# A change to a kernel

A Trainium2 kernel in Tile. Each change is traced through the code before it is run; then its result is given, and at the end why.

## The inputs

The reference program's inputs, by name, type and shape:

~~~text
x: float32 [6250, 256]
src: int32 [100000]
dst: int32 [100000]
edge_weight: float32 [100000]
L0_gnn_eps: float32 [1]
L0_gnn_W1: float32 [256, 256]
L0_gnn_b1: float32 [256]
L0_gnn_g1: float32 [256]
L0_gnn_be1: float32 [256]
L0_gnn_W2: float32 [256, 256]
L0_gnn_b2: float32 [256]
L0_gnn_g2: float32 [256]
L0_gnn_be2: float32 [256]
L0_ffn_Wr: float32 [256, 8]
L0_ffn_br: float32 [8]
L0_ffn_ln_g: float32 [8, 256]
L0_ffn_ln_b: float32 [8, 256]
L0_ffn_W1: float32 [8, 256, 1024]
L0_ffn_b1: float32 [8, 1024]
L0_ffn_W2: float32 [8, 1024, 256]
L0_ffn_b2: float32 [8, 256]
L1_gnn_c1_w1: float32 [256, 256]
L1_gnn_c1_b1: float32 [256]
L1_gnn_c1_w2: float32 [256, 256]
L1_gnn_c1_b2: float32 [256]
L1_gnn_c1_g: float32 [256]
L1_gnn_c1_b: float32 [256]
L1_gnn_bn1_g: float32 [256]
L1_gnn_bn1_b: float32 [256]
L1_gnn_c2_w1: float32 [256, 256]
L1_gnn_c2_b1: float32 [256]
L1_gnn_c2_w2: float32 [256, 256]
L1_gnn_c2_b2: float32 [256]
L1_gnn_c2_g: float32 [256]
L1_gnn_c2_b: float32 [256]
L1_gnn_bn2_g: float32 [256]
L1_gnn_bn2_b: float32 [256]
L1_ffn_sW1: float32 [256, 256]
L1_ffn_sb1: float32 [256]
L1_ffn_sW2: float32 [256, 128]
L1_ffn_sb2: float32 [128]
L1_ffn_sW3: float32 [128, 256]
L1_ffn_sb3: float32 [256]
L1_ffn_eW1: float32 [4, 256, 128]
L1_ffn_eb1: float32 [4, 128]
L1_ffn_eW2: float32 [4, 128, 64]
L1_ffn_eb2: float32 [4, 64]
L1_ffn_eW3: float32 [4, 64, 256]
L1_ffn_eb3: float32 [4, 256]
L1_ffn_gW: float32 [256, 4]
L1_ffn_gb: float32 [4]
~~~

## The kernel

This version passes the check below.

~~~python
from contextlib import ExitStack
import concourse.bass as bass
import concourse.tile as tile
from concourse import mybir
from concourse._compat import with_exitstack
F32 = mybir.dt.float32
I32 = mybir.dt.int32
AF = mybir.ActivationFunctionType
OP = mybir.AluOpType
AX = mybir.AxisListType
PSUM = bass.MemoryType.PSUM
P = 128
N = 6250
D = 256
KD = D // P
E = 100000
NT = (N + P - 1) // P
TG = 7
NG = NT // TG
BT = 4
TB = BT * P
SB = 2
NACC = 4
NROW = 6400
EC = E // P
ER = E - EC * P
NC = EC + (1 if ER else 0)
EG = 46
X0 = 8
H0 = 1024
X1 = 4
BNC = 250
EPS = 1e-5
VECS = [
    ("L0_gnn_b1", 2), ("L0_gnn_g1", 2), ("L0_gnn_be1", 2),
    ("L0_gnn_b2", 2), ("L0_gnn_g2", 2), ("L0_gnn_be2", 2),
    ("L1_gnn_c1_b2", 2), ("L1_gnn_c1_g", 2), ("L1_gnn_c1_b", 2),
    ("L1_gnn_bn1_g", 2), ("L1_gnn_bn1_b", 2),
    ("L1_gnn_c2_b2", 2), ("L1_gnn_c2_g", 2), ("L1_gnn_c2_b", 2),
    ("L1_gnn_bn2_g", 2), ("L1_gnn_bn2_b", 2),
    ("L0_ffn_ln_g", 2 * X0), ("L0_ffn_ln_b", 2 * X0), ("L0_ffn_b1", 8 * X0),
    ("L1_ffn_sb1", 2), ("L1_ffn_sb2", 1), ("L1_ffn_eb1", X1),
]
VAT, NV = {}, 0
for _n, _k in VECS:
    VAT[_n] = NV
    NV += _k
def rows_of(t):
    return min(P, N - t * P)
@with_exitstack
def gnn_ffn_kernel(ctx: ExitStack, tc: tile.TileContext, a: dict, out: bass.AP):
    nc = tc.nc
    def dram(name, rows):
        return nc.dram_tensor(name, (rows, D), F32, kind="Internal").ap()
    tables = [dram(f"table{i}", N) for i in range(3)]
    accs = [[dram(f"acc{i}_{k}", NROW) for k in range(NACC)] for i in range(3)]
    const = ctx.enter_context(tc.tile_pool(name="const", bufs=1))
    big = ctx.enter_context(tc.tile_pool(name="big", bufs=1))
    small = ctx.enter_context(tc.tile_pool(name="small", bufs=3))
    X = big.tile([P, NT, D], F32, name="X")
    A = big.tile([P, KD, N], F32, name="A")
    def load_edges(ap, name, dt):
        t = const.tile([P, NC], dt, name=name)
        if ER:
            nc.gpsimd.memset(t[:, EC:], 0)
        nc.sync.dma_start(t[:, :EC], ap[:EC * P].rearrange("(p c) -> p c", p=P))
        if ER:
            nc.sync.dma_start(t[:ER, EC:], ap[EC * P:].rearrange("(p c) -> p c", c=1))
        return t
    def load_groups(g):
        t0, t1 = g * TG, (g + 1) * TG
        full = [t for t in range(t0, t1) if rows_of(t) == P]
        nc.sync.dma_start(X[:, t0:t0 + len(full), :],
                          a["x"][t0 * P:(t0 + len(full)) * P].rearrange("(t p) d -> p t d", p=P))
        for t in range(t0 + len(full), t1):
            nc.sync.dma_start(X[:rows_of(t), t, :], a["x"][t * P:t * P + rows_of(t)])
    def store_group(table, src, g):
        t0, t1 = g * TG, (g + 1) * TG
        full = [t for t in range(t0, t1) if rows_of(t) == P]
        nc.sync.dma_start(table[t0 * P:(t0 + len(full)) * P].rearrange("(t p) d -> p t d", p=P),
                          src[:, :len(full), :])
        for t in range(t0 + len(full), t1):
            nc.sync.dma_start(table[t * P:t * P + rows_of(t)], src[:rows_of(t), t - t0, :])
    load_groups(0)
    s_i = load_edges(a["src"], "s_i", I32)
    d_i = load_edges(a["dst"], "d_i", I32)
    for g in range(1, NG):
        load_groups(g)
    w_e = load_edges(a["edge_weight"], "w_e", F32)
    vec = const.tile([P, NV], F32, name="vec")
    nc.sync.dma_start(vec, a["vecs"])
    def v(name, k=0):
        return vec[:, VAT[name] + k:VAT[name] + k + 1]
    jp = const.tile([P, P], I32, name="jp")
    nc.gpsimd.iota(jp, pattern=[[1, P]], base=0, channel_multiplier=-1)
    ident = const.tile([P, P], F32, name="ident")
    nc.vector.tensor_scalar(ident, jp, 0.0, None, op0=OP.is_equal)
    before = const.tile([P, P], F32, name="before")
    nc.vector.tensor_scalar(before, jp, 0.0, None, op0=OP.is_lt)
    spare_i = const.tile([P, 1], I32, name="spare_i")
    nc.gpsimd.iota(spare_i, pattern=[[1, 1]], base=N, channel_multiplier=1)
    spare = const.tile([P, 1], F32, name="spare")
    nc.vector.tensor_copy(spare, spare_i)
    ones = const.tile([1, P], F32, name="ones")
    nc.gpsimd.memset(ones, 1.0)
    eps_c = const.tile([P, 1], F32, name="eps_c")
    nc.gpsimd.memset(eps_c, EPS)
    zero = const.tile([P, D], F32, name="zero")
    nc.gpsimd.memset(zero, 0.0)
    geps = const.tile([P, 1], F32, name="geps")
    e_ap = a["L0_gnn_eps"]
    nc.sync.dma_start(geps, bass.AP(tensor=e_ap.tensor, offset=e_ap.offset, ap=[[0, P], [1, 1]]))
    nc.vector.tensor_scalar(geps, geps, 1.0, None, op0=OP.add)
    t_f = const.tile([P, NC], F32, name="t_f")
    idx = const.tile([P, NC], I32, name="idx")
    def clear(i, src, first=0, t0=0, t1=NROW // P):
        for k in range(first, NACC):
            nc.sync.dma_start(accs[i][k].rearrange("(p t) d -> p t d", p=P)[:, t0:t1, :],
                              src[:, None, :].to_broadcast([P, t1 - t0, D]))
    def weight(pool, name, shape, src, **kw):
        t = pool.tile(shape, F32, name=name, **kw)
        nc.sync.dma_start(t, src)
        return t
    def square(pool, name):
        return weight(pool, name, [P, KD, D], a[name].rearrange("(k p) m -> p k m", p=P))
    def row(pool, name):
        n = a[name].shape[0]
        return weight(pool, name, [1, n], a[name].rearrange("(o n) -> o n", o=1))
    def ln_stats(tiles):
        n = len(tiles)
        mv = small.tile([P, TG, 2], F32, name="ln_mv")
        if any(t.shape[0] < P for t in tiles):
            nc.vector.memset(mv, 1.0)
        for i, t in enumerate(tiles):
            r = t.shape[0]
            st = small.tile([P, 6], F32, name="ln_st")
            nc.vector.bn_stats(st[:r], t)
            nc.vector.bn_aggr(mv[:r, i, :], st[:r])
        rstd = small.tile([P, TG], F32, name="ln_rstd")
        nc.scalar.activation(rstd[:, :n], mv[:, :n, 1], AF.Sqrt, bias=eps_c)
        nc.vector.reciprocal(rstd[:, :n], rstd[:, :n])
        return mv, rstd
    def ln_apply(dst, src, mv, rstd, i):
        r = src.shape[0]
        nc.vector.tensor_scalar(dst, src, mv[:r, i, 0:1], rstd[:r, i:i + 1],
                                op0=OP.subtract, op1=OP.mult)
    def x_tiles(g):
        return [X[:rows_of(t), t, :] for t in range(g * TG, (g + 1) * TG)]
    def to_features(psum, dst, src):
        r = src.shape[0]
        tp = psum.tile([P, KD, P], F32, name="tp")
        for k in range(KD):
            nc.tensor.transpose(tp[:, k, :r], src[:, k * P:(k + 1) * P], ident[:r, :r])
        nc.scalar.copy(dst, tp[:, :, :r])
    def bn_coeffs(Z, gamma, beta, k):
        st = small.tile([P, N // BNC, 6], F32, name="bn_st", bufs=2)
        for i in range(N // BNC):
            nc.vector.bn_stats(st[:, i, :], Z[:, k, i * BNC:(i + 1) * BNC])
        mv = small.tile([P, 2], F32, name="bn_mv")
        nc.vector.bn_aggr(mv, st.rearrange("p c s -> p (c s)"))
        sc = small.tile([P, 1], F32, name="bn_sc")
        nc.scalar.activation(sc, mv[:, 1:2], AF.Sqrt, bias=eps_c)
        nc.vector.reciprocal(sc, sc)
        nc.vector.tensor_tensor(sc, sc, gamma, OP.mult)
        sh = small.tile([P, 1], F32, name="bn_sh")
        nc.vector.tensor_tensor(sh, mv[:, 0:1], sc, OP.mult)
        nc.vector.tensor_tensor(sh, beta, sh, OP.subtract)
        return sc, sh
    def pieces(step):
        return [(n0, min(step, N - n0)) for n0 in range(0, N, step)]
    def bn_relu(Z, g, b, residual=None):
        for k in range(KD):
            sc, sh = bn_coeffs(Z, v(g, k), v(b, k), k)
            for n0, n in pieces(3 * TB):
                z = Z[:, k, n0:n0 + n]
                if residual is None:
                    nc.scalar.activation(z, z, AF.Relu, bias=sh, scale=sc)
                else:
                    nc.vector.scalar_tensor_tensor(z, z, sc, residual[:, k, n0:n0 + n],
                                                   op0=OP.mult, op1=OP.add)
                    nc.scalar.activation(z, z, AF.Relu, bias=sh)
    def add_bias(dst, ps, bias, turn):
        if turn % 2:
            nc.vector.tensor_scalar(dst, ps, bias, None, op0=OP.add)
        else:
            nc.scalar.activation(dst, ps, AF.Identity, bias=bias)
    def dense(psum, W, rhs, dst, bias, n):
        for m in range(KD):
            ps = psum.tile([P, TB], F32, name="dense")
            for k in range(KD):
                nc.tensor.matmul(ps[:, :n], W[:, k, m * P:(m + 1) * P], rhs(k),
                                 start=(k == 0), stop=(k == KD - 1))
            add_bias(dst(m), ps[:, :n], v(bias, m), m)
    def first_of_equals(c0, c1, psum, work):
        n = c1 - c0
        ct = work.tile([P, EG], F32, name="ct")
        for q0 in range(c0, c1, 4):
            qs = range(q0, min(q0 + 4, c1))
            pt = psum.tile([P, 4, P], F32, name="pt")
            for c in qs:
                nc.tensor.transpose(pt[:, c - q0, :], t_f[:, c:c + 1].to_broadcast([P, P]), ident)
            for c in qs:
                scr = work.tile([P, P], F32, name="scr")
                nc.vector.scalar_tensor_tensor(scr, pt[:, c - q0, :], t_f[:, c:c + 1], before,
                                               op0=OP.is_equal, op1=OP.mult,
                                               accum_out=ct[:, c - c0:c - c0 + 1])
        off = work.tile([P, EG], F32, name="off")
        tf = t_f[:, c0:c1]
        nc.vector.tensor_scalar(off[:, :n], tf, float(N), None, op0=OP.is_ge)
        nc.vector.tensor_tensor(ct[:, :n], ct[:, :n], off[:, :n], OP.add)
        nc.vector.tensor_scalar(ct[:, :n], ct[:, :n], 0.0, None, op0=OP.is_gt)
        nc.vector.tensor_scalar(off[:, :n], tf, spare, -1.0, op0=OP.subtract, op1=OP.mult)
        nc.vector.tensor_tensor(off[:, :n], off[:, :n], ct[:, :n], OP.mult)
        nc.vector.tensor_tensor(idx[:, c0:c1], off[:, :n], tf, OP.add)
    def edge_pass(i, source, target=None):
        prepare = target is not None
        if prepare:
            nc.vector.tensor_copy(t_f, target)
        with tc.tile_pool(name=f"eg{i}", bufs=10) as gp, tc.tile_pool(name=f"ew{i}", bufs=4) as wp, \
                tc.tile_pool(name=f"ept{i}", bufs=3, space=PSUM) as ptp, \
                tc.tile_pool(name=f"epm{i}", bufs=4, space=PSUM) as pmp:
            if prepare:
                first_of_equals(0, min(EG, NC), ptp, wp)
            for e0 in range(0, NC, EG):
                e1 = min(NC, e0 + EG)
                if i + 1 < len(accs):
                    z = wp.tile([P, D], F32, name="z")
                    nc.vector.memset(z, 0.0)
                    step = -(-(NROW // P) * EG // NC)
                    z0 = e0 // EG * step
                    if z0 < NROW // P:
                        clear(i + 1, z, t0=z0, t1=min(z0 + step, NROW // P))
                if prepare and e1 < NC:
                    first_of_equals(e1, min(e1 + EG, NC), ptp, wp)
                for q0 in range(e0, e1, 4):
                    pt = ptp.tile([P, 4, P], F32, name="pt")
                    for c in range(q0, min(q0 + 4, e1)):
                        r = P if c < EC else ER
                        g = gp.tile([P, D], F32, name="g")
                        nc.gpsimd.indirect_dma_start(
                            out=g[:r], out_offset=None, in_=tables[i],
                            in_offset=bass.IndirectOffsetOnAxis(ap=source[:r, c:c + 1], axis=0))
                        nc.tensor.transpose(pt[:r, c - q0, :r], t_f[:r, c:c + 1].to_broadcast([r, r]),
                                            ident[:r, :r])
                        sw = wp.tile([P, P], F32, name="sw")
                        nc.vector.tensor_scalar(sw[:r, :r], pt[:r, c - q0, :r], t_f[:r, c:c + 1],
                                                w_e[:r, c:c + 1], op0=OP.is_equal, op1=OP.mult)
                        pm = pmp.tile([P, D], F32, name="pm")
                        nc.tensor.matmul(pm[:r], sw[:r, :r], g[:r], start=True, stop=True)
                        m = gp.tile([P, D], F32, name="m")
                        nc.scalar.copy(m[:r], pm[:r])
                        nc.gpsimd.indirect_dma_start(
                            out=accs[i][c % NACC],
                            out_offset=bass.IndirectOffsetOnAxis(ap=idx[:r, c:c + 1], axis=0),
                            in_=m[:r], in_offset=None, compute_op=OP.add)
    def sums_dense(i, W, Z, bias):
        with tc.tile_pool(name=f"sd{i}", bufs=2) as sp, \
                tc.tile_pool(name=f"sdt{i}", bufs=3, space=PSUM) as tpp, \
                tc.tile_pool(name=f"sdp{i}", bufs=4, space=PSUM) as pp:
            for n0, n in pieces(TB):
                hT = sp.tile([P, KD, TB], F32, name="hT")
                for c0 in range(0, n, SB * P):
                    q = min(SB, (n - c0 + P - 1) // P)
                    cn = min(n - c0, q * P)
                    r0 = n0 + c0
                    parts = []
                    for k in range(NACC):
                        s = sp.tile([P, SB, D], F32, name=f"s{k}")
                        nc.sync.dma_start(
                            s[:, :q, :],
                            accs[i][k][r0:r0 + q * P].rearrange("(t p) d -> p t d", p=P))
                        parts.append(s)
                    for x, y in ((0, 1), (2, 3), (0, 2)):
                        nc.vector.tensor_tensor(parts[x][:, :q, :], parts[x][:, :q, :],
                                                parts[y][:, :q, :], OP.add)
                    tp = tpp.tile([P, KD, SB * P], F32, name="tp")
                    for k in range(KD):
                        for t in range(q):
                            nc.tensor.transpose(tp[:, k, t * P:(t + 1) * P],
                                                parts[0][:, t, k * P:(k + 1) * P], ident)
                    nc.scalar.copy(hT[:, :, c0:c0 + cn], tp[:, :, :cn])
                dense(pp, W, lambda k: hT[:, k, :n], lambda m: Z[:, m, n0:n0 + n], bias, n)
    def add_back(Z, name):
        with tc.tile_pool(name=name, bufs=3, space=PSUM) as pp:
            for t in range(NT):
                r = rows_of(t)
                ps = pp.tile([P, D], F32, name="back")
                for k in range(KD):
                    nc.tensor.transpose(ps[:r, k * P:(k + 1) * P], Z[:, k, t * P:t * P + r], ident)
                nc.vector.tensor_tensor(X[:r, t, :], X[:r, t, :], ps[:r], OP.add)
    def softmax(T, n):
        mx = small.tile([P, NT], F32, name="sm_mx", bufs=1)
        nc.vector.tensor_reduce(mx, T, AX.X, OP.max)
        nc.vector.tensor_tensor(T, T, mx[:, :, None].to_broadcast([P, NT, n]), OP.subtract)
        nc.scalar.activation(T, T, AF.Exp)
        nc.vector.tensor_reduce(mx, T, AX.X, OP.add)
        nc.vector.reciprocal(mx, mx)
        nc.vector.tensor_tensor(T, T, mx[:, :, None].to_broadcast([P, NT, n]), OP.mult)
    def top2(pool, T, n):
        rank = pool.tile([P, NT, n], F32, name="rank")
        nc.vector.memset(rank, 0.0)
        gt = pool.tile([P, NT, n], F32, name="gt")
        for j in range(n):
            one = T[:, :, j:j + 1]
            nc.vector.tensor_tensor(gt[:, :, :j + 1], one.to_broadcast([P, NT, j + 1]),
                                    T[:, :, :j + 1], OP.is_gt)
            if j + 1 < n:
                nc.vector.tensor_tensor(gt[:, :, j + 1:], one.to_broadcast([P, NT, n - j - 1]),
                                        T[:, :, j + 1:], OP.is_ge)
            nc.vector.tensor_tensor(rank, rank, gt, OP.add)
        nc.vector.tensor_scalar(rank, rank, 2.0, None, op0=OP.is_lt)
        return rank
    def normalize(T, sel, n):
        nc.vector.tensor_tensor(T, T, sel, OP.mult)
        sm = small.tile([P, NT], F32, name="nm_sm", bufs=1)
        nc.vector.tensor_reduce(sm, T, AX.X, OP.add)
        nc.vector.reciprocal(sm, sm)
        nc.vector.tensor_tensor(T, T, sm[:, :, None].to_broadcast([P, NT, n]), OP.mult)
    with tc.tile_pool(name="ln0", bufs=2) as lp:
        for g in range(NG):
            mv, rstd = ln_stats(x_tiles(g))
            xn = lp.tile([P, TG, D], F32, name="xn")
            own = lp.tile([P, TG, D], F32, name="own")
            for i, x in enumerate(x_tiles(g)):
                r = x.shape[0]
                ln_apply(xn[:r, i, :], x, mv, rstd, i)
                nc.scalar.activation(own[:r, i, :], xn[:r, i, :], AF.Copy, scale=geps[:r])
            store_group(tables[0], xn, g)
            store_group(accs[0][0], own, g)
        clear(0, zero, first=1)
        rest = NROW - N
        nc.sync.dma_start(accs[0][0][N:N + P], zero)
        nc.sync.dma_start(accs[0][0][N + P:NROW], zero[:rest - P])
    edge_pass(0, d_i, s_i)
    with tc.tile_pool(name="b0", bufs=1) as bp:
        w01, w02 = square(bp, "L0_gnn_W1"), square(bp, "L0_gnn_W2")
        B = bp.tile([P, KD, N], F32, name="B")
        sums_dense(0, w01, A, "L0_gnn_b1")
        bn_relu(A, "L0_gnn_g1", "L0_gnn_be1")
        with tc.tile_pool(name="g0p", bufs=4, space=PSUM) as pp:
            for n0, n in pieces(TB):
                dense(pp, w02, lambda k: A[:, k, n0:n0 + n], lambda m: B[:, m, n0:n0 + n],
                      "L0_gnn_b2", n)
        bn_relu(B, "L0_gnn_g2", "L0_gnn_be2")
        add_back(B, "back0")
    with tc.tile_pool(name="f0c", bufs=1) as fc, tc.tile_pool(name="f0w", bufs=2) as fw:
        wr = weight(fc, "wr", [P, KD, X0], a["L0_ffn_Wr"].rearrange("(k p) e -> p k e", p=P))
        br = row(fc, "L0_ffn_br")
        b2 = weight(fc, "fb2", [X0, D], a["L0_ffn_b2"])
        G = fc.tile([P, NT, X0], F32, name="G")
        nc.vector.memset(G, 0.0)
        with tc.tile_pool(name="f0x", bufs=2) as xp, \
                tc.tile_pool(name="f0t", bufs=4, space=PSUM) as tpp, \
                tc.tile_pool(name="f0l", bufs=2, space=PSUM) as plp:
            for g in range(NG):
                mv, rstd = ln_stats(x_tiles(g))
                xt = xp.tile([P, TG, D], F32, name="xt")
                tiles = []
                for i, x in enumerate(x_tiles(g)):
                    r = x.shape[0]
                    tiles.append(xt[:r, i, :])
                    ln_apply(tiles[i], x, mv, rstd, i)
                mv, rstd = ln_stats(tiles)
                for i, x in enumerate(tiles):
                    r, t = x.shape[0], g * TG + i
                    xT = xp.tile([P, KD, P], F32, name="xT")
                    to_features(tpp, xT[:, :, :r], x)
                    pl = plp.tile([P, X0], F32, name="pl")
                    for k in range(KD):
                        nc.tensor.matmul(pl[:r], xT[:, k, :r], wr[:, k, :], start=(k == 0), stop=False)
                    nc.tensor.matmul(pl[:r], ones[:, :r], br, start=False, stop=True)
                    nc.vector.tensor_copy(G[:r, t, :], pl[:r])
                    xn = xp.tile([P, D], F32, name="xn")
                    ln_apply(xn[:r], x, mv, rstd, i)
                    to_features(tpp, A[:, :, t * P:t * P + r], xn[:r])
            softmax(G, X0)
            sel = top2(xp, G, X0)
            normalize(G, sel, X0)
            for t in range(NT):
                r = rows_of(t)
                tp = tpp.tile([P, KD, P], F32, name="tp")
                nc.tensor.transpose(tp[:X0, 0, :r], G[:r, t, :], ident[:r, :r])
                gT = xp.tile([X0, P], F32, name="gT")
                nc.scalar.copy(gT[:, :r], tp[:X0, 0, :r])
                tb = tpp.tile([P, D], F32, name="tp")
                nc.tensor.matmul(tb[:r], gT[:, :r], b2, start=True, stop=True)
                nc.vector.tensor_tensor(X[:r, t, :], X[:r, t, :], tb[:r], OP.add)
        with tc.tile_pool(name="f0", bufs=2) as fp, \
                tc.tile_pool(name="f0h", bufs=4, space=PSUM) as ph, \
                tc.tile_pool(name="f0y", bufs=4, space=PSUM) as py:
            MH = H0 // P
            for e in range(X0):
                we1 = weight(fw, "we1", [P, KD, H0], a["L0_ffn_W1"][e].rearrange("(k p) m -> p k m", p=P))
                we2 = weight(fw, "we2", [P, MH, D], a["L0_ffn_W2"][e].rearrange("(m p) d -> p m d", p=P))
                for n0, n in pieces(TB):
                    xe = fp.tile([P, KD, TB], F32, name="xe")
                    for k in range(KD):
                        nc.vector.tensor_scalar(xe[:, k, :n], A[:, k, n0:n0 + n],
                                                v("L0_ffn_ln_g", e * KD + k), v("L0_ffn_ln_b", e * KD + k),
                                                op0=OP.mult, op1=OP.add)
                    hT = fp.tile([P, MH, TB], F32, name="hT")
                    for m in range(MH):
                        ps = ph.tile([P, TB], F32, name="ph")
                        for k in range(KD):
                            nc.tensor.matmul(ps[:, :n], we1[:, k, m * P:(m + 1) * P], xe[:, k, :n],
                                             start=(k == 0), stop=(k == KD - 1))
                        nc.scalar.activation(hT[:, m, :n], ps[:, :n], AF.Gelu,
                                             bias=v("L0_ffn_b1", e * MH + m))
                    for q in range((n + P - 1) // P):
                        t = n0 // P + q
                        r = rows_of(t)
                        ps = py.tile([P, D], F32, name="py")
                        for m in range(MH):
                            nc.tensor.matmul(ps[:r], hT[:, m, q * P:q * P + r], we2[:, m, :],
                                             start=(m == 0), stop=(m == MH - 1))
                        nc.vector.scalar_tensor_tensor(X[:r, t, :], ps[:r], G[:r, t, e:e + 1], X[:r, t, :],
                                                       op0=OP.mult, op1=OP.add)
    with tc.tile_pool(name="g1w", bufs=1) as gw, tc.tile_pool(name="b1", bufs=1) as bp:
        c11, c12 = square(gw, "L1_gnn_c1_w1"), square(gw, "L1_gnn_c1_w2")
        c21, c22 = square(gw, "L1_gnn_c2_w1"), square(gw, "L1_gnn_c2_w2")
        r11, r21 = row(gw, "L1_gnn_c1_b1"), row(gw, "L1_gnn_c2_b1")
        B = bp.tile([P, KD, N], F32, name="B")
        def tile_hidden(pool, psum, table, Z, W, bias, g):
            hs = pool.tile([P, TG, D], F32, name="hs")
            for i in range(TG):
                t = g * TG + i
                r = rows_of(t)
                ps = psum.tile([P, D], F32, name="hid")
                for k in range(KD):
                    nc.tensor.matmul(ps[:r], Z[:, k, t * P:t * P + r], W[:, k, :], start=(k == 0), stop=False)
                nc.tensor.matmul(ps[:r], ones[:, :r], bias, start=False, stop=True)
                nc.scalar.activation(hs[:r, i, :], ps[:r], AF.Relu)
            store_group(table, hs, g)
        with tc.tile_pool(name="g1x", bufs=2) as xp, \
                tc.tile_pool(name="g1t", bufs=3, space=PSUM) as tpp, \
                tc.tile_pool(name="g1p", bufs=3, space=PSUM) as pp:
            for g in range(NG):
                mv, rstd = ln_stats(x_tiles(g))
                for i, x in enumerate(x_tiles(g)):
                    r, t = x.shape[0], g * TG + i
                    xn = xp.tile([P, D], F32, name="xn")
                    ln_apply(xn[:r], x, mv, rstd, i)
                    to_features(tpp, A[:, :, t * P:t * P + r], xn[:r])
                tile_hidden(xp, pp, tables[1], A, c11, r11, g)
        edge_pass(1, s_i, d_i)
        sums_dense(1, c12, B, "L1_gnn_c1_b2")
        bn_relu(B, "L1_gnn_c1_g", "L1_gnn_c1_b")
        bn_relu(B, "L1_gnn_bn1_g", "L1_gnn_bn1_b")
        with tc.tile_pool(name="g2x", bufs=2) as xp, tc.tile_pool(name="g2p", bufs=4, space=PSUM) as pp:
            for g in range(NG):
                tile_hidden(xp, pp, tables[2], B, c21, r21, g)
        edge_pass(2, s_i)
        sums_dense(2, c22, B, "L1_gnn_c2_b2")
        bn_relu(B, "L1_gnn_c2_g", "L1_gnn_c2_b")
        bn_relu(B, "L1_gnn_bn2_g", "L1_gnn_bn2_b", residual=A)
        add_back(B, "back1")
    with tc.tile_pool(name="f1w", bufs=1) as fw, tc.tile_pool(name="f1", bufs=2) as fp:
        sw1 = weight(fw, "sw1", [P, KD, D], a["L1_ffn_sW1"].rearrange("(k p) m -> p k m", p=P))
        sw2 = weight(fw, "sw2", [P, KD, P], a["L1_ffn_sW2"].rearrange("(k p) m -> p k m", p=P))
        sw3 = weight(fw, "sw3", [P, D], a["L1_ffn_sW3"])
        ew1 = weight(fw, "ew1", [P, X1 * KD, P], a["L1_ffn_eW1"].rearrange("e (k p) m -> p (e k) m", p=P))
        ew2 = weight(fw, "ew2", [P, X1, 64], a["L1_ffn_eW2"].rearrange("e p m -> p e m"))
        ew3 = weight(fw, "ew3", [64, X1, D], a["L1_ffn_eW3"].rearrange("e p m -> p e m"))
        gw = weight(fw, "gw", [P, KD, X1], a["L1_ffn_gW"].rearrange("(k p) e -> p k e", p=P))
        gb = row(fw, "L1_ffn_gb")
        eb2 = weight(fw, "eb2", [64, X1], a["eb2_cols"])
        b3 = fw.tile([X1 + 1, D], F32, name="b3")
        nc.sync.dma_start(b3[:X1], a["L1_ffn_eb3"])
        nc.sync.dma_start(b3[X1:], a["L1_ffn_sb3"].rearrange("(o n) -> o n", o=1))
        G = fw.tile([P, NT, X1], F32, name="G1")
        nc.vector.memset(G, 0.0)
        G5 = fw.tile([P, NT, X1 + 1], F32, name="G5")
        with tc.tile_pool(name="f1x", bufs=2) as xp, \
                tc.tile_pool(name="f1t", bufs=4, space=PSUM) as tpp, \
                tc.tile_pool(name="f1l", bufs=2, space=PSUM) as plp:
            for g in range(NG):
                mv, rstd = ln_stats(x_tiles(g))
                for i, x in enumerate(x_tiles(g)):
                    r, t = x.shape[0], g * TG + i
                    xn = xp.tile([P, D], F32, name="xn")
                    ln_apply(xn[:r], x, mv, rstd, i)
                    to_features(tpp, A[:, :, t * P:t * P + r], xn[:r])
                    pl = plp.tile([P, X1], F32, name="pl")
                    for k in range(KD):
                        nc.tensor.matmul(pl[:r], A[:, k, t * P:t * P + r], gw[:, k, :],
                                         start=(k == 0), stop=False)
                    nc.tensor.matmul(pl[:r], ones[:, :r], gb, start=False, stop=True)
                    nc.vector.tensor_copy(G[:r, t, :], pl[:r])
            softmax(G, X1)
            sel = top2(xp, G, X1)
            mx = small.tile([P, NT], F32, name="sm_mx", bufs=1)
            nc.vector.tensor_reduce(mx, G, AX.X, OP.max)
            nc.vector.tensor_tensor(G, G, mx[:, :, None].to_broadcast([P, NT, X1]), OP.subtract)
            nc.scalar.activation(G, G, AF.Exp)
            normalize(G, sel, X1)
            nc.vector.memset(G5, 1.0)
            nc.vector.tensor_copy(G5[:, :, :X1], G)
        with tc.tile_pool(name="f1h", bufs=4, space=PSUM) as ph, \
                tc.tile_pool(name="f1y", bufs=4, space=PSUM) as py:
            for n0, n in pieces(TB):
                xb = lambda k: A[:, k, n0:n0 + n]
                s1 = fp.tile([P, KD, TB], F32, name="s1")
                for m in range(KD):
                    ps = ph.tile([P, TB], F32, name="ph")
                    for k in range(KD):
                        nc.tensor.matmul(ps[:, :n], sw1[:, k, m * P:(m + 1) * P], xb(k),
                                         start=(k == 0), stop=(k == KD - 1))
                    nc.scalar.activation(s1[:, m, :n], ps[:, :n], AF.Relu, bias=v("L1_ffn_sb1", m))
                h1 = fp.tile([P, X1, TB], F32, name="h1")
                for e in range(X1):
                    ps = ph.tile([P, TB], F32, name="ph")
                    for k in range(KD):
                        nc.tensor.matmul(ps[:, :n], ew1[:, e * KD + k, :], xb(k),
                                         start=(k == 0), stop=(k == KD - 1))
                    nc.scalar.activation(h1[:, e, :n], ps[:, :n], AF.Relu, bias=v("L1_ffn_eb1", e))
                s2 = fp.tile([P, TB], F32, name="s2")
                ps = ph.tile([P, TB], F32, name="ph")
                for k in range(KD):
                    nc.tensor.matmul(ps[:, :n], sw2[:, k, :], s1[:, k, :n],
                                     start=(k == 0), stop=(k == KD - 1))
                nc.scalar.activation(s2[:, :n], ps[:, :n], AF.Relu, bias=v("L1_ffn_sb2"))
                h2 = fp.tile([64, X1, TB], F32, name="h2")
                for e in range(X1):
                    ps = ph.tile([P, TB], F32, name="ph")
                    nc.tensor.matmul(ps[:64, :n], ew2[:, e, :], h1[:, e, :n], start=True, stop=True)
                    nc.scalar.activation(h2[:, e, :n], ps[:64, :n], AF.Relu, bias=eb2[:, e:e + 1])
                for q in range((n + P - 1) // P):
                    t = n0 // P + q
                    r = rows_of(t)
                    at = slice(q * P, q * P + r)
                    tp = py.tile([P, D], F32, name="py")
                    nc.tensor.transpose(tp[:X1 + 1, :r], G5[:r, t, :], ident[:r, :r])
                    gT = fp.tile([X1 + 1, P], F32, name="gT")
                    nc.scalar.copy(gT[:, :r], tp[:X1 + 1, :r])
                    ps = py.tile([P, D], F32, name="py")
                    nc.tensor.matmul(ps[:r], s2[:, at], sw3, start=True, stop=False)
                    nc.tensor.matmul(ps[:r], gT[:, :r], b3, start=False, stop=True)
                    nc.vector.tensor_tensor(X[:r, t, :], X[:r, t, :], ps[:r], OP.add)
                    for e in range(X1):
                        ps = py.tile([P, D], F32, name="py")
                        nc.tensor.matmul(ps[:r], h2[:, e, at], ew3[:, e, :], start=True, stop=True)
                        nc.vector.scalar_tensor_tensor(X[:r, t, :], ps[:r], G[:r, t, e:e + 1], X[:r, t, :],
                                                       op0=OP.mult, op1=OP.add)
                    if r < P:
                        nc.sync.dma_start(out[t * P:t * P + r], X[:r, t, :])
                if n == TB:
                    t0 = n0 // P
                    nc.sync.dma_start(out[n0:n0 + n].rearrange("(t p) d -> p t d", p=P),
                                      X[:, t0:t0 + BT, :])
_INS = [
    "x", "src", "dst", "edge_weight", "L0_gnn_eps", "L0_gnn_W1", "L0_gnn_W2",
    "L0_ffn_Wr", "L0_ffn_br", "L0_ffn_W1", "L0_ffn_W2", "L0_ffn_b2",
    "L1_gnn_c1_w1", "L1_gnn_c1_b1", "L1_gnn_c1_w2", "L1_gnn_c2_w1", "L1_gnn_c2_b1", "L1_gnn_c2_w2",
    "L1_ffn_sW1", "L1_ffn_sW2", "L1_ffn_sW3", "L1_ffn_sb3",
    "L1_ffn_eW1", "L1_ffn_eW2", "L1_ffn_eW3", "L1_ffn_eb3", "L1_ffn_gW", "L1_ffn_gb",
]
def kernel(**inputs):
    import numpy as _np
    import concourse.bacc as _bacc
    import concourse.tile as _tile
    from concourse import mybir as _mybir
    from concourse.bass_utils import run_bass_kernel_spmd as _run
    nc = _bacc.Bacc("TRN2", target_bir_lowering=False, num_devices=1)
    given = {name: _np.asarray(inputs[name]) for name in _INS}
    given["vecs"] = _np.concatenate([_np.asarray(inputs[n]).reshape(-1, P).T for n, _ in VECS], axis=1)
    given["eb2_cols"] = _np.asarray(inputs["L1_ffn_eb2"]).T
    arrays, args = {}, {}
    for name, arr in given.items():
        arr = _np.ascontiguousarray(arr)
        arrays[f"in_{name}_dram"] = arr
        args[name] = nc.dram_tensor(f"in_{name}_dram", arr.shape, _mybir.dt.from_np(arr.dtype),
                                    kind="ExternalInput").ap()
    out = nc.dram_tensor("out_0_dram", (N, D), F32, kind="ExternalOutput").ap()
    with _tile.TileContext(nc) as tc:
        gnn_ffn_kernel(tc, args, out)
    r = _run(nc, [arrays], core_ids=[0])
    return r.results[0]["out_0_dram"]
~~~

## The check

Each version is built for the chip and then run in the instruction-level simulator with its race detector on. The run must end, and the outputs must be finite and agree with the reference within bounds. A version can fail by a data race, a semaphore race, a deadlock, NaN or inf, wrong values, a read of memory that it has not written, or a refusal by the build. The simulator fills memory that was never written with NaN and refuses most reads of bytes that still belong to an earlier tile. Tile gives a tile its slot at its first write; tiles of one tag take their slots in the order in which the code first writes them, while other ready work may be reordered; a deadlock over slots is found when the kernel is built.

## Change 1, to the kernel above

~~~diff
--- before.py
+++ after.py
@@ -29,6 +29,10 @@
 X0 = 8
 H0 = 1024
 X1 = 4
+ST = 256
+SQ = ST // P
+NST = (2 * N + X0 * (ST - 1)) // ST
+RW = 266
 BNC = 250
 EPS = 1e-5
 VECS = [
@@ -53,12 +57,16 @@
     def dram(name, rows):
         return nc.dram_tensor(name, (rows, D), F32, kind="Internal").ap()
     tables = [dram(f"table{i}", N) for i in range(3)]
+    slots = nc.dram_tensor("slots", (NST * ST, RW), F32, kind="Internal").ap()
+    mixed = dram("mixed", NROW)
     accs = [[dram(f"acc{i}_{k}", NROW) for k in range(NACC)] for i in range(3)]
     const = ctx.enter_context(tc.tile_pool(name="const", bufs=1))
     big = ctx.enter_context(tc.tile_pool(name="big", bufs=1))
     small = ctx.enter_context(tc.tile_pool(name="small", bufs=3))
     X = big.tile([P, NT, D], F32, name="X")
-    A = big.tile([P, KD, N], F32, name="A")
+    wide = big.tile([P, NT * RW], F32, name="wide")
+    A = wide[:, :KD * N].rearrange("p (k n) -> p k n", k=KD)
+    rows = wide.rearrange("p (t w) -> p t w", w=RW)
     def load_edges(ap, name, dt):
         t = const.tile([P, NC], dt, name=name)
         if ER:
@@ -67,13 +75,13 @@
         if ER:
             nc.sync.dma_start(t[:ER, EC:], ap[EC * P:].rearrange("(p c) -> p c", c=1))
         return t
-    def load_groups(g):
+    def load_groups(g, src):
         t0, t1 = g * TG, (g + 1) * TG
         full = [t for t in range(t0, t1) if rows_of(t) == P]
         nc.sync.dma_start(X[:, t0:t0 + len(full), :],
-                          a["x"][t0 * P:(t0 + len(full)) * P].rearrange("(t p) d -> p t d", p=P))
+                          src[t0 * P:(t0 + len(full)) * P].rearrange("(t p) d -> p t d", p=P))
         for t in range(t0 + len(full), t1):
-            nc.sync.dma_start(X[:rows_of(t), t, :], a["x"][t * P:t * P + rows_of(t)])
+            nc.sync.dma_start(X[:rows_of(t), t, :], src[t * P:t * P + rows_of(t)])
     def store_group(table, src, g):
         t0, t1 = g * TG, (g + 1) * TG
         full = [t for t in range(t0, t1) if rows_of(t) == P]
@@ -81,11 +89,11 @@
                           src[:, :len(full), :])
         for t in range(t0 + len(full), t1):
             nc.sync.dma_start(table[t * P:t * P + rows_of(t)], src[:rows_of(t), t - t0, :])
-    load_groups(0)
+    load_groups(0, a["x"])
     s_i = load_edges(a["src"], "s_i", I32)
     d_i = load_edges(a["dst"], "d_i", I32)
     for g in range(1, NG):
-        load_groups(g)
+        load_groups(g, a["x"])
     w_e = load_edges(a["edge_weight"], "w_e", F32)
     vec = const.tile([P, NV], F32, name="vec")
     nc.sync.dma_start(vec, a["vecs"])
@@ -101,6 +109,12 @@
     nc.gpsimd.iota(spare_i, pattern=[[1, 1]], base=N, channel_multiplier=1)
     spare = const.tile([P, 1], F32, name="spare")
     nc.vector.tensor_copy(spare, spare_i)
+    num_i = const.tile([P, 64], I32, name="num_i")
+    nc.gpsimd.iota(num_i, pattern=[[1, 64]], base=0, channel_multiplier=0)
+    num = const.tile([P, 64], F32, name="num")
+    nc.vector.tensor_copy(num, num_i)
+    here = const.tile([P, 1], F32, name="here")
+    nc.vector.tensor_scalar(here, spare, float(N + rows_of(NT - 1)), None, op0=OP.is_lt)
     ones = const.tile([1, P], F32, name="ones")
     nc.gpsimd.memset(ones, 1.0)
     eps_c = const.tile([P, 1], F32, name="eps_c")
@@ -113,6 +127,12 @@
     nc.vector.tensor_scalar(geps, geps, 1.0, None, op0=OP.add)
     t_f = const.tile([P, NC], F32, name="t_f")
     idx = const.tile([P, NC], I32, name="idx")
+    with tc.tile_pool(name="blank", bufs=1) as kp:
+        blank = kp.tile([P, RW], F32, name="blank")
+        nc.gpsimd.memset(blank, 0.0)
+        nc.vector.tensor_copy(blank[:, D + X0:D + X0 + 1].bitcast(I32), spare_i)
+        nc.sync.dma_start(slots.rearrange("(t p) w -> p t w", p=P),
+                          blank[:, None, :].to_broadcast([P, NST * SQ, RW]))
     def clear(i, src, first=0, t0=0, t1=NROW // P):
         for k in range(first, NACC):
             nc.sync.dma_start(accs[i][k].rearrange("(p t) d -> p t d", p=P)[:, t0:t1, :],
@@ -224,7 +244,7 @@
             for e0 in range(0, NC, EG):
                 e1 = min(NC, e0 + EG)
                 if i + 1 < len(accs):
-                    z = wp.tile([P, D], F32, name="z")
+                    z = wp.tile([P, D], F32, name="z", bufs=1)
                     nc.vector.memset(z, 0.0)
                     step = -(-(NROW // P) * EG // NC)
                     z0 = e0 // EG * step
@@ -343,15 +363,20 @@
                       "L0_gnn_b2", n)
         bn_relu(B, "L0_gnn_g2", "L0_gnn_be2")
         add_back(B, "back0")
-    with tc.tile_pool(name="f0c", bufs=1) as fc, tc.tile_pool(name="f0w", bufs=2) as fw:
+    with tc.tile_pool(name="f0c", bufs=1) as fc:
         wr = weight(fc, "wr", [P, KD, X0], a["L0_ffn_Wr"].rearrange("(k p) e -> p k e", p=P))
         br = row(fc, "L0_ffn_br")
         b2 = weight(fc, "fb2", [X0, D], a["L0_ffn_b2"])
         G = fc.tile([P, NT, X0], F32, name="G")
         nc.vector.memset(G, 0.0)
-        with tc.tile_pool(name="f0x", bufs=2) as xp, \
-                tc.tile_pool(name="f0t", bufs=4, space=PSUM) as tpp, \
-                tc.tile_pool(name="f0l", bufs=2, space=PSUM) as plp:
+        NPAR = 2 * KD + H0 // P
+        par = fc.tile([P, NST, NPAR], F32, name="par")
+        hot = fc.tile([P, NST, X0], F32, name="hot")
+        ex_i = fc.tile([P, NST], I32, name="ex_i")
+        with tc.tile_pool(name="f0x", bufs=2) as xp, tc.tile_pool(name="f0s", bufs=1) as sp, \
+                tc.tile_pool(name="f0t", bufs=3, space=PSUM) as tpp, \
+                tc.tile_pool(name="f0l", bufs=2, space=PSUM) as plp, \
+                tc.tile_pool(name="f0k", bufs=1, space=PSUM) as pkp:
             for g in range(NG):
                 mv, rstd = ln_stats(x_tiles(g))
                 xt = xp.tile([P, TG, D], F32, name="xt")
@@ -370,12 +395,90 @@
                         nc.tensor.matmul(pl[:r], xT[:, k, :r], wr[:, k, :], start=(k == 0), stop=False)
                     nc.tensor.matmul(pl[:r], ones[:, :r], br, start=False, stop=True)
                     nc.vector.tensor_copy(G[:r, t, :], pl[:r])
-                    xn = xp.tile([P, D], F32, name="xn")
-                    ln_apply(xn[:r], x, mv, rstd, i)
-                    to_features(tpp, A[:, :, t * P:t * P + r], xn[:r])
+                    ln_apply(rows[:r, t, :D], x, mv, rstd, i)
             softmax(G, X0)
             sel = top2(xp, G, X0)
             normalize(G, sel, X0)
+            after = sp.tile([P, P], F32, name="after")
+            nc.vector.tensor_scalar(after, jp, 0.0, None, op0=OP.is_gt)
+            full = sp.tile([P, P], F32, name="full")
+            nc.gpsimd.memset(full, 1.0)
+            last = rows_of(NT - 1)
+            if last < P:
+                nc.vector.tensor_scalar(sel[:, NT - 1, :], sel[:, NT - 1, :], here, None, op0=OP.mult)
+            place = sp.tile([P, NT, X0], F32, name="place")
+            total = sp.tile([P, NT, X0], F32, name="total")
+            upto = sp.tile([P, NT, X0], F32, name="upto")
+            for dst, tri in ((place, after), (total, full)):
+                pk = pkp.tile([P, NT, X0], F32, name="pk")
+                nc.tensor.matmul(pk, tri, sel, start=True, stop=True)
+                nc.vector.tensor_copy(dst, pk)
+            unit = sp.tile([P, NT], F32, name="unit")
+            nc.vector.memset(unit, 1.0)
+            for e in range(X0):
+                nc.vector.tensor_tensor_scan(upto[:, :, e], unit, total[:, :, e], 0.0, OP.mult, OP.add)
+            count = sp.tile([P, X0], F32, name="count")
+            nc.vector.tensor_copy(count, upto[:, NT - 1, :])
+            nc.vector.tensor_tensor(upto, upto, total, OP.subtract)
+            nc.vector.tensor_tensor(place, place, upto, OP.add)
+            step = sp.tile([P, NT], F32, name="step")
+            nc.vector.tensor_scalar(step, num[:, :NT], float(ST), None, op0=OP.mult)
+            more = sp.tile([P, X0, NT], F32, name="more")
+            nc.vector.tensor_tensor(more, count[:, :, None].to_broadcast([P, X0, NT]),
+                                    step[:, None, :].to_broadcast([P, X0, NT]), OP.is_gt)
+            nt = sp.tile([P, X0], F32, name="nt")
+            nc.vector.tensor_reduce(nt, more, AX.X, OP.add)
+            end = sp.tile([P, X0], F32, name="end")
+            nc.vector.tensor_tensor_scan(end, unit[:, :X0], nt, 0.0, OP.mult, OP.add)
+            first = sp.tile([P, X0], F32, name="first")
+            nc.vector.tensor_tensor(first, end, nt, OP.subtract)
+            nc.vector.tensor_scalar(first, first, float(ST), None, op0=OP.mult)
+            nc.vector.tensor_tensor(place, place, first[:, None, :].to_broadcast([P, NT, X0]), OP.add)
+            far = float(NST * ST)
+            both = sp.tile([P, 2, NT], F32, name="both")
+            one = sp.tile([P, NT, X0], F32, name="one")
+            nc.vector.tensor_tensor(one, place, sel, OP.mult)
+            nc.vector.tensor_reduce(both[:, 1, :], one, AX.X, OP.max)
+            nc.vector.tensor_scalar(place, place, far, None, op0=OP.subtract)
+            nc.vector.tensor_tensor(place, place, sel, OP.mult)
+            nc.vector.tensor_reduce(both[:, 0, :], place, AX.X, OP.min)
+            nc.vector.tensor_scalar(both[:, 0, :], both[:, 0, :], far, None, op0=OP.add)
+            both_i = fc.tile([P, 2, NT], I32, name="both_i")
+            nc.vector.tensor_copy(both_i, both)
+            nc.vector.tensor_copy(rows[:, :, D:D + X0], G)
+            nc.vector.memset(rows[:, :, D + X0 + 1:], 0.0)
+            tok = sp.tile([P, NT], I32, name="tok")
+            nc.gpsimd.iota(tok, pattern=[[P, NT]], base=0, channel_multiplier=1)
+            nc.vector.tensor_copy(rows[:, :, D + X0].bitcast(I32), tok)
+            for t in range(NT):
+                r = rows_of(t)
+                for j in range(2):
+                    nc.gpsimd.indirect_dma_start(
+                        out=slots, in_=rows[:r, t, :], in_offset=None,
+                        out_offset=bass.IndirectOffsetOnAxis(ap=both_i[:r, j, t:t + 1], axis=0))
+            past = sp.tile([P, NST, X0], F32, name="past")
+            nc.vector.tensor_tensor(past, num[:, :NST, None].to_broadcast([P, NST, X0]),
+                                    end[:, None, :].to_broadcast([P, NST, X0]), OP.is_ge)
+            ex = sp.tile([P, NST], F32, name="ex")
+            nc.vector.tensor_reduce(ex, past, AX.X, OP.add)
+            nc.vector.tensor_scalar(ex, ex, float(X0 - 1), None, op0=OP.min)
+            nc.vector.tensor_copy(ex_i, ex)
+            nc.vector.tensor_tensor(hot, num[:, None, :X0].to_broadcast([P, NST, X0]),
+                                    ex[:, :, None].to_broadcast([P, NST, X0]), OP.is_equal)
+            for e in range(X0):
+                c0 = 0
+                for name, k in (("L0_ffn_ln_g", KD), ("L0_ffn_ln_b", KD), ("L0_ffn_b1", H0 // P)):
+                    c = VAT[name] + e * k
+                    mine = vec[:, None, c:c + k].to_broadcast([P, NST, k])
+                    h = hot[:, :, e:e + 1].to_broadcast([P, NST, k])
+                    if e == 0:
+                        nc.vector.tensor_tensor(par[:, :, c0:c0 + k], mine, h, OP.mult)
+                    else:
+                        pt = sp.tile([P, NST, H0 // P], F32, name="pt")
+                        nc.vector.tensor_tensor(pt[:, :, :k], mine, h, OP.mult)
+                        nc.vector.tensor_tensor(par[:, :, c0:c0 + k], par[:, :, c0:c0 + k],
+                                                pt[:, :, :k], OP.add)
+                    c0 += k
             for t in range(NT):
                 r = rows_of(t)
                 tp = tpp.tile([P, KD, P], F32, name="tp")
@@ -385,36 +488,84 @@
                 tb = tpp.tile([P, D], F32, name="tp")
                 nc.tensor.matmul(tb[:r], gT[:, :r], b2, start=True, stop=True)
                 nc.vector.tensor_tensor(X[:r, t, :], X[:r, t, :], tb[:r], OP.add)
-        with tc.tile_pool(name="f0", bufs=2) as fp, \
+            for g in range(NG):
+                store_group(mixed, X[:, g * TG:(g + 1) * TG, :], g)
+            nc.sync.dma_start(mixed[N:N + P], zero)
+        with tc.tile_pool(name="f0w", bufs=3) as fw, \
+                tc.tile_pool(name="f0", bufs=2) as fp, tc.tile_pool(name="f0i", bufs=2) as ip, \
+                tc.tile_pool(name="f0p", bufs=1, space=PSUM) as ptp, \
                 tc.tile_pool(name="f0h", bufs=4, space=PSUM) as ph, \
-                tc.tile_pool(name="f0y", bufs=4, space=PSUM) as py:
+                tc.tile_pool(name="f0y", bufs=2, space=PSUM) as py:
             MH = H0 // P
-            for e in range(X0):
-                we1 = weight(fw, "we1", [P, KD, H0], a["L0_ffn_W1"][e].rearrange("(k p) m -> p k m", p=P))
-                we2 = weight(fw, "we2", [P, MH, D], a["L0_ffn_W2"][e].rearrange("(m p) d -> p m d", p=P))
-                for n0, n in pieces(TB):
-                    xe = fp.tile([P, KD, TB], F32, name="xe")
+            exs = []
+            def expert_of(t):
+                if t % 16 == 0:
+                    exs[:] = nc.values_load_multi_w_load_instructions(
+                        ex_i[0:1, t:min(t + 16, NST)], engines=[mybir.EngineType.SP], min_val=0, max_val=X0 - 1,
+                        skip_runtime_bounds_check_because="clamped to the experts on the chip")[1]
+                return exs[t % 16]
+            def load(t):
+                ev = expert_of(t)
+                we1 = fw.tile([P, KD, H0], F32, name="we1")
+                nc.sync.dma_start(we1, a["L0_ffn_W1"][bass.ds(ev, 1)].rearrange("e (k p) m -> p (e k) m", p=P))
+                we2 = fw.tile([P, MH, D], F32, name="we2")
+                nc.sync.dma_start(we2, a["L0_ffn_W2"][bass.ds(ev, 1)].rearrange("e (m p) d -> p (e m) d", p=P))
+                xs = ip.tile([P, SQ, RW], F32, name="xs")
+                nc.sync.dma_start(xs, slots[t * ST:(t + 1) * ST].rearrange("(q p) w -> p q w", p=P))
+                return we1, we2, xs
+            def features(t, xs):
+                tp = ptp.tile([P, KD, ST], F32, name="xp")
+                for k in range(KD):
+                    for q in range(SQ):
+                        nc.tensor.transpose(tp[:, k, q * P:(q + 1) * P], xs[:, q, k * P:(k + 1) * P], ident)
+                xe = fp.tile([P, KD, ST], F32, name="xe")
+                for k in range(KD):
+                    nc.vector.tensor_scalar(xe[:, k, :], tp[:, k, :], par[:, t, k:k + 1],
+                                            par[:, t, KD + k:KD + k + 1], op0=OP.mult, op1=OP.add)
+                ws = ip.tile([P, SQ], F32, name="ws", bufs=4)
+                at = ip.tile([P, SQ], I32, name="at", bufs=4)
+                nc.vector.tensor_copy(at, xs[:, :, D + X0].bitcast(I32))
+                scr = ip.tile([P, X0], F32, name="scr")
+                for q in range(SQ):
+                    nc.vector.scalar_tensor_tensor(scr, xs[:, q, D:D + X0], 1.0, hot[:, t, :],
+                                                   op0=OP.mult, op1=OP.mult, accum_out=ws[:, q:q + 1])
+                return xe, ws, at
+            def hidden(t, we1, xe):
+                hT = fp.tile([P, MH, ST], F32, name="hT")
+                for m in range(MH):
+                    ps = ph.tile([P, ST], F32, name="ph")
                     for k in range(KD):
-                        nc.vector.tensor_scalar(xe[:, k, :n], A[:, k, n0:n0 + n],
-                                                v("L0_ffn_ln_g", e * KD + k), v("L0_ffn_ln_b", e * KD + k),
-                                                op0=OP.mult, op1=OP.add)
-                    hT = fp.tile([P, MH, TB], F32, name="hT")
+                        nc.tensor.matmul(ps, we1[:, k, m * P:(m + 1) * P], xe[:, k, :],
+                                         start=(k == 0), stop=(k == KD - 1))
+                    nc.scalar.activation(hT[:, m, :], ps, AF.Gelu, bias=par[:, t, 2 * KD + m:2 * KD + m + 1])
+                return hT
+            def back(t, we2, hT, at, ws):
+                for q in range(SQ):
+                    ps = py.tile([P, D], F32, name="py")
                     for m in range(MH):
-                        ps = ph.tile([P, TB], F32, name="ph")
-                        for k in range(KD):
-                            nc.tensor.matmul(ps[:, :n], we1[:, k, m * P:(m + 1) * P], xe[:, k, :n],
-                                             start=(k == 0), stop=(k == KD - 1))
-                        nc.scalar.activation(hT[:, m, :n], ps[:, :n], AF.Gelu,
-                                             bias=v("L0_ffn_b1", e * MH + m))
-                    for q in range((n + P - 1) // P):
-                        t = n0 // P + q
-                        r = rows_of(t)
-                        ps = py.tile([P, D], F32, name="py")
-                        for m in range(MH):
-                            nc.tensor.matmul(ps[:r], hT[:, m, q * P:q * P + r], we2[:, m, :],
-                                             start=(m == 0), stop=(m == MH - 1))
-                        nc.vector.scalar_tensor_tensor(X[:r, t, :], ps[:r], G[:r, t, e:e + 1], X[:r, t, :],
-                                                       op0=OP.mult, op1=OP.add)
+                        nc.tensor.matmul(ps, hT[:, m, q * P:(q + 1) * P], we2[:, m, :],
+                                         start=(m == 0), stop=(m == MH - 1))
+                    yo = ip.tile([P, D], F32, name="yo", bufs=3)
+                    nc.vector.tensor_scalar(yo, ps, ws[:, q:q + 1], None, op0=OP.mult)
+                    nc.gpsimd.indirect_dma_start(
+                        out=mixed, in_=yo, in_offset=None, compute_op=OP.add,
+                        out_offset=bass.IndirectOffsetOnAxis(ap=at[:, q:q + 1], axis=0))
+            now = load(0)
+            fx = features(0, now[2])
+            held = None
+            for t in range(NST):
+                (we1, we2, xs), (xe, ws, at) = now, fx
+                if t + 1 < NST:
+                    now = load(t + 1)
+                hT = hidden(t, we1, xe)
+                if t + 1 < NST:
+                    fx = features(t + 1, now[2])
+                if held:
+                    back(*held)
+                held = (t, we2, hT, at, ws)
+            back(*held)
+        for g in range(NG):
+            load_groups(g, mixed)
     with tc.tile_pool(name="g1w", bufs=1) as gw, tc.tile_pool(name="b1", bufs=1) as bp:
         c11, c12 = square(gw, "L1_gnn_c1_w1"), square(gw, "L1_gnn_c1_w2")
         c21, c22 = square(gw, "L1_gnn_c2_w1"), square(gw, "L1_gnn_c2_w2")
~~~

### Trace

1. Hunks in order.
- Constants: ST=256, SQ=2, NST=(12500+2040)//256=56, RW=266.
- DRAM `slots` [14336,266] and `mixed` [6400,256]; `A` and `rows` become views of `wide` [P,13034].
- `load_groups` takes a source.
- New const tiles `num_i`, `num`, `here`.
- Pool `blank` fills `slots`.
- `z` gets bufs=1.
- Layer-0 FFN: pools f0s, f0k; `par`, `hot`, `ex_i`; f0t 4→3.
- Normalised rows go to `rows`; slot numbers, scatter into `slots`, expert per slot tile.
- `X` stored to `mixed`; the expert loop runs over 56 slot tiles, scatter-adds into `mixed`; `X` is reloaded.

2. The alias. `wide` is 49·266·4 = 52136 B; `A` covers the first 12500 elements. Is `A` live when `rows` overwrites it? Its last layer-0 read is the `dense(pp, w02, ...)` loop; its next use is the write by `to_features` in g1x, over all N columns. Both views belong to one tile, so the accesses are tracked. No live data is lost.

3. Bytes of `rows` read by the scatter `rows[:r, t, :]`. Columns 0..255 come from `ln_apply(rows[:r, t, :D], ...)`, 256..263 from the copy of `G`, 264 from `tok`, 265 from the memset. For t=48, r=106; partitions 106..127 of `:D` are not rewritten and not read, since the scatter takes `:r`.

4. `blank`. Zero row, column 264 holds the int32 N+p. The destination `(t p) w -> p t w` with 112 copies gives row t·128+p the index N+p. An unfilled slot therefore points to rows 6250..6377 of `mixed`, which `mixed[N:N + P]` zeroes. Within one scatter (one q, 128 partitions) the spare indices differ by partition. Descriptors: 128·112/16 = 896 per engine, far below 65,535. The pool closes after the DMA's read is tracked.

5. Ranks within an expert. `jp[p,j] = j-p`, so `after[p,j]=1` for j>p; `matmul(pk, after, sel)` gives out[j] = Σ_{p<j} sel[p]: earlier tokens in the tile. `full` gives the tile total on all partitions. `pk` holds 49·8 = 392 fp32, 1568 B, inside one bank; bufs=1 serialises the two uses through the copy. Padding rows: `G` is 0 there, softmax uniform, finite; `here` is N+p < N+106, which zeroes `sel` for p≥106 before the matmuls. The scan yields an inclusive sum over t; `count` is copied before `upto - total` turns it exclusive. Ranks are unique per expert.

6. Does `top2` select exactly two? For element i, `gt` counts j≥i with T_j > T_i and j<i with T_j ≥ T_i: a strict order, so `rank < 2` holds for two. The total is 12500.

7. Tile counts. `nt` = #{k<49: count > 256k} = ceil(count/256), at most 25. Σ ceil ≤ (12500+8·255)/256 = 56.8, so ≤ 56 = NST. `end` inclusive, `first` = 256·(end−nt). The largest slot is below 14336. `both[:,1]` = max of place·sel is the larger slot (always >0, as the two slots differ). `both[:,0]`: place−far is negative on the selected two and 0 elsewhere; the min plus far is the smaller slot. Values are exact integers in fp32. Padding partitions give `far` in `both[:,0]` and 0 in `both[:,1]`, excluded by `both_i[:r, ...]`.

8. Expert of slot tile. `ex[t]` = #{e: t ≥ end[e]}. Example end = 7,14,…: t=6→0, t=7→1. An expert with nt=0 is skipped, since its `end` equals the previous. Tiles past the last `end` give 8, clamped to 7; their slots are blank, gates 0. `num[:, :56]` fits 64. `par` columns: 0..1 gamma, 2..3 beta, 4..11 b1, matching `par[:, t, k]`, `KD + k`, `2 * KD + m`; e=0 writes all 12 columns before any accumulation. `pt` is written `[:, :, :k]` and read the same.

9. Values. Blank slots: x=0, xe=beta, finite; `ws`=0; `yo`=0 added to spare rows. A token sits once per expert and a slot tile has one expert, so indices are unique within one scatter-add, as the Trainium skill, "DMA: Bandwidth & Descriptors", requires. `ws` = Σ gates·hot = G[token, e]. `mixed` starts as X plus the b2 term, stored after that loop. The sum equals the old one, whose unselected experts had gate 0.

10. Order on DRAM. The same page warns that accumulates beside another access of the same bytes lose writes. Each scatter names the whole of `mixed` as `out`, so Tile's access tracking sees overlap with the stores, the zeroing, each other scatter and the reload; likewise `slots`: fill, 98 scatters, then reads. All are ordinary tracked operands outside any `tile_critical`. Rows 6378..6399 of `mixed` stay unwritten but no index reaches them.

11. PSUM. First block: `tp` 3 × 1 bank, `pl` 2, `pk` 1: 6. Second block: `xp` [P,2,256] fp32 = 2048 B, 1 bank; `ph` 4; `py` 2: 7 of 8. Each transpose writes 128 columns inside the bank; accumulation groups have their own tiles.

12. Slots of the pipeline. Trip t: `load(t+1)`, `hidden(t)`, `features(t+1)`, `back(t-1)`. `we2`: t−1, t, t+1 live, 3 slots; `we2(t+1)` needs t−2, read in trip t−1. `xs` 2: t+1 needs t−1, read in trip t−2. `hT` 2: `hT(t)` needs t−2, read by `back` in trip t−1. `xe(t+1)` needs t−1, freed in trip t−1. `ws`, `at`: three live, four slots. Trip 55 skips load and features, then `back(54)`, `back(55)`. No slot waits on later work.

13. SBUF, expert block, bytes per partition. big 50176+52136 = 102312. const: five edge tiles 5·3128 = 15640, `vec` 136·4 = 544, three 512, `zero` 1024, `num` pair 512, `ones` 512, small columns: about 20000. small about 2500. fc: `G` 1568, `par` 2688, `hot` 1792, `b2` 1024, rest under 1000: about 8000. fw 3·16384 = 49152; fp 2·(2048+8192) = 20480; ip 4256+3072+small, about 7700. Total about 210,100 of about 212,800. The margin is under 3 KiB, with padding unknown at the byte level; at 32 B per tile it adds under 1 KiB. It fits narrowly. Phase g1: 124,800 + gw 10240 + `B` 50000 = 185,040; `sums_dense` adds 2·4096 + 8·2048 = 24576, giving about 209,600; `edge_pass` adds 20480+2048+1024+ prepare tiles 3520 = 27072, giving about 212,100 by these rounded sums. Correcting const exactly: 15640+544+1536+1024+512+512+20 = 19788; small 168+72+84+1200+48+392 = 1964; base 124,064; edge phase 124,064+60,240+27,072 = 211,376, about 1.4 KiB spare. `z` at bufs=1 returns 3072 B against growth of 2136+516+..., so this phase is slightly smaller than before. `sums_dense` grows 2652 B but stays at 208,880.

14. Registers. `expert_of` loads 16 values at t=0,16,32,48 (last 8) on SP, the engine that issues the weight DMAs, clamped 0..7. `ex_i` is written by the vector copy beforehand; whether the register load is tracked and whether 16 registers fit is builder code not printed. The Trainium skill does not say.

15. Forecast. No certain fault was found. The riskiest new access is the scatter-add into `mixed`, closed by unique `at` indices and the `mixed[N:N + P]` zeroing. Remaining risk is a build refusal from the thin SBUF margin, registers, or the strided scan operands. A pass is expected.

Verdict before the run: it passes the check (chance of passing: 66 in 100).

### Result

The version passed the check.

## Why change 1 passed

A near version read memory that it had not written, or went out of bounds:

~~~text
RuntimeError: Attempt to read data for sbuf tensor wide_65 (id: 7) accessed memory that's partially uninitialized
~~~

From that version to this one:

~~~diff
--- before.py
+++ after.py
@@ -447,4 +447,5 @@
             nc.vector.tensor_copy(both_i, both)
             nc.vector.tensor_copy(rows[:, :, D:D + X0], G)
+            nc.vector.memset(rows[:, :, D + X0 + 1:], 0.0)
             tok = sp.tile([P, NT], I32, name="tok")
             nc.gpsimd.iota(tok, pattern=[[P, NT]], base=0, channel_multiplier=1)
~~~

The weakest place is the alias of `rows` on `wide`. The scatter into `slots` reads `rows[:r, t, :]`, all 266 columns of each row. Four writers cover them: `ln_apply(rows[:r, t, :D], ...)` columns 0..255, the copy of `G` 256..263, the copy of `tok` 264, and `nc.vector.memset(rows[:, :, D + X0 + 1:], 0.0)` column 265.

The earlier writes through `A` cover only `wide[:, :KD * N]`, elements 0..12499. Column 265 of row t is element 266·t+265: 12501 for t=46, 12767 for t=47, 13033 for t=48. Without the memset those three elements per partition have no writer, while for t≤45 (up to 12235) they hold old `A` data. That fits "partially uninitialized" on `wide_65`. The message names the tensor, not the instruction; the scatter is the only instruction in the code that reads those elements, first at t=46.

The rule comes from the check and its message: every byte that a DMA such as this scatter reads from an SBUF tile must have been written, used or not. Column 265 travels into `slots` and `xs`, and `features` reads only columns 0..264, so on a chip the missing line would likely leave the output unchanged (not run).

The scatter-adds into `mixed` keep unique indices, as the Trainium skill, "DMA: Bandwidth & Descriptors", requires: `blank` gives empty slots the rows N+p.

The trace in hindsight. The forecast was right. Step 3 decided it: it assigned column 265 to the memset. Step 15 ranked the scatter-add into `mixed` riskiest; the near version failed at the read of `rows` instead.

Step 13 has false figures. "big 50176+52136" holds, but `VECS` sums to 135 columns, so `vec` takes 540 B, not "136·4 = 544"; const is 19784, not 19788, and the edge phase 211,372. "`z` at bufs=1 returns 3072 B against growth of 2136+516" is right, a gain of 420 B. "prepare tiles 3520" is right for pass 1; `edge_pass(2, s_i)` has no target and writes no `z`, so pass 2 is 4544 B smaller. The expert block was summed from rounded-up parts: exactly it is 208,932 B before padding, so about 3,900 B remain, not "under 3 KiB".

Steps 10 and 14 rested on unprinted builder behaviour. The pass settles space, registers, scan operands and DRAM ordering for build and simulator, not the chip.

To carry over. When a change sends a whole padded row of an aliased tile through a DMA, list a writer for every column, the pad included, and check whether the earlier view's writes reach the tile's tail before counting them as cover.
